# A change to a kernel

A Trainium2 kernel in raw Bass. Each change is traced through the code before it is run; then its result is given, and at the end why.

## The inputs

From the reference program:

~~~python
kernel_name = 'mk_vit_tower_d2_tok_img1024_r4_8d6f5a'
~~~

The reference program's inputs, by name, type and shape:

~~~text
x: float32 [32, 96, 96, 3]
L0_tok_W_proj: float32 [256, 768]
L0_tok_b_proj: float32 [256]
L0_tok_pos_emb: float32 [36, 256]
L0_attn_Wq: float32 [256, 256]
L0_attn_bq: float32 [256]
L0_attn_Wk: float32 [256, 256]
L0_attn_bk: float32 [256]
L0_attn_Wv: float32 [256, 256]
L0_attn_bv: float32 [256]
L0_attn_Wo: float32 [256, 256]
L0_attn_bo: float32 [256]
L0_ffn_base_w: float32 [256, 256]
L0_ffn_base_b: float32 [256]
L0_ffn_lora_A: float32 [256, 8]
L0_ffn_lora_B: float32 [8, 8, 256]
L0_ffn_router_w: float32 [8, 256]
L0_ffn_router_b: float32 [8]
L1_attn_Qw: float32 [256, 256]
L1_attn_Kw: float32 [256, 256]
L1_attn_Vw: float32 [256, 256]
L1_ffn_W_r: float32 [256, 256]
L1_ffn_W_k: float32 [256, 256]
L1_ffn_W_v: float32 [256, 256]
L1_ffn_mu_r: float32 [256]
L1_ffn_mu_k: float32 [256]
~~~

## The kernel

This version passes the check below. Parts that the changes do not touch are left out, as marked.

~~~python
from contextlib import ExitStack
import concourse.bass as bass
from concourse import mybir
F32 = mybir.dt.float32
BF16 = mybir.dt.bfloat16
F32R = mybir.dt.float32r
ALU = mybir.AluOpType
ACT = mybir.ActivationFunctionType
AX = mybir.AxisListType.X
P = 128
B, HW, C = 32, 96, 3
PATCH = 16
GRID = HW // PATCH
NTOK = GRID * GRID
PD = PATCH * PATCH * C
KC = PD // P
E = 256
KT = E // P
NH, DH = 16, 16
HPT = P // DH
NE, R = 8, 8
LORA_SCALING = 16.0 / R
LN_EPS = 1e-5
DEN_EPS = 1e-6
STEP_IMGS = 8
STEPS = B // STEP_IMGS
STOK = STEP_IMGS * NTOK
IMGS = [3, 3, 2]
U = len(IMGS)
T = [n * NTOK for n in IMGS]
OFF = [0, T[0], T[0] + T[1]]
TMAX = max(T)
NEG = -1e30
FB = 5
PE_BODY = """
    B_tr1.0 F_k0 F_k1 F_q0 B_tr1.1 F_q1 B_tr1.2 B_ffn0 B_ffn1 B_ffn2 P_tok0 B_z0 B_z1 F_v0 B_lora0
    B_lora1 F_v1 P_tok1 B_z2 F_v2 B_lora2 B_tr2.0 F_sc0 B_tr2.1 B_atv0 B_tr2.2 B_atv1 B_sc0 B_atv2
    B_sc1 B_pt0 B_sc2 F_sc1 B_pv0 B_pt1 B_pt2 P_tok2 B_pv1 B_pv2 F_den0 F_den1 F_sc2 B_tr3.0 P_tr0.0
    F_sc3 B_tr3.1 F_av0 F_sc4 B_tr3.2 B_rk0 B_rk1 B_rk2 B_out0 B_out1 F_wo0 F_sc5 F_av1 B_out2
    P_tr0.1 F_wo1 F_av2 P_tr0.2 F_wo2
"""
ACT_BODY = """
    B_ct1.0 B_ct1.1 P_x0 B_ct1.2 F_k0 F_k1 B_ffn0 P_x1 B_ffn1 F_q0 B_z0 B_ffn2 B_z1 F_q1 F_spr0 P_x2
    B_z2 B_ap2.0 B_ap2.1 B_ct2.0 B_ct2.1 B_ap2.2 B_atv0 B_ct2.2 F_spr1 B_atv1 B_sc0 B_atv2 B_pt0
    B_sc1 B_sc2 B_pt1 B_pt2 B_ap3.0 P_ap0.0 B_ct3.0 B_ap3.1 B_ct3.1 B_ap3.2 B_ct3.2 P_ct0.0 B_rk0
    B_rk1 P_ap0.1 B_rk2 F_ap1.0 P_ct0.1 P_ap0.2 P_ct0.2 F_ap1.1 F_ap1.2
"""
DVE_BODY = """
    B_ffn0 B_h2a0 B_lmax0 F_k0 B_lsub0 B_ffn1 B_lmax1 B_lsub1 B_lrec0 B_ffn2 B_gate0 B_lmax2 B_lrec1
    B_h2a1 B_gate1 B_z0 B_z1 B_lsub2 F_k1 F_q0 B_lrec2 P_tok0 B_h2a2 B_gate2 P_st0.0 B_lora0 B_z2
    B_st2.0 B_lora1 B_mv2.0 B_ve2.0 F_v0 B_st2.1 F_cum0 B_mv2.1 B_ve2.1 F_v1 B_lora2 B_st2.2 B_mv2.2
    B_ve2.2 F_q1 P_tok1 F_sc0 B_sc0 F_cum1 P_mv0.0 B_smax0 B_nmax0 P_st0.1 B_sc1 B_prec0 P_mv0.1
    B_smax1 B_nmax1 B_sc2 B_smax2 F_v2 B_nmax2 F_sc1 B_prec1 B_pv0 P_ve0.0 B_st3.0 B_mv3.0 B_prec2
# ... lines 54 to 58 left out
POOL_BODY = """
# ... lines 60 to 63 left out
def vit_tower_kernel(nc, a):
    out = a["out"].rearrange("b n e -> (b n) e")
    ctx = ExitStack()
    with ctx:
        def sb(name, shape, dt=F32):
            return ctx.enter_context(nc.sbuf_tensor(name, shape, dt))
        def sem(name):
            return ctx.enter_context(nc.semaphore(name))
        bank = [ctx.enter_context(nc.psum_tensor(f"bank{k}", [P, 512], F32)) for k in range(8)]
        names = ["L0_attn_Wk", "L0_attn_Wv", "L0_attn_Wq", "L0_attn_Wo",
                 "L1_attn_Qw", "L1_attn_Kw", "L1_attn_Vw", "L1_ffn_W_r", "L1_ffn_W_k", "L1_ffn_W_v"]
        wp_hi, wp_lo = sb("wp_hi", [P, KC, E], F32R), sb("wp_lo", [P, KC, E], F32R)
        WP_HALVES = [slice(0, KC // 2), slice(KC // 2, KC)]
        SPLIT = names[:3]
        w_hi = {n: sb(n + "_hi", [P, KT, E], F32R) for n in SPLIT}
        w_lo = {n: sb(n + "_lo", [P, KT, E], F32R) for n in SPLIT}
        wT = {n: sb(n + "_T", [P, KT, E]) for n in names[3:]}
        NCAT = E + NE + R
        wcat = sb("wcat", [P, KT, NCAT])
        G = sb("G", [P, KT, E])
        loraB = sb("loraB", [P, E])
        ident = sb("ident", [P, P])
        pos = sb("pos", [TMAX, E])
        bproj = sb("bproj", [TMAX, E])
        bv = sb("bv", [TMAX, E])
        bo = sb("bo", [TMAX, E])
        baseb = sb("baseb", [TMAX, E])
        routb = sb("routb", [TMAX, NE])
        bq = sb("bq", [P, KT])
        bk = sb("bk", [P, KT])
        bq1 = sb("bq1", [P, KT])
        bk1 = sb("bk1", [P, KT])
        nbq = sb("nbq", [P, KT])
        nbk = sb("nbk", [P, KT])
        mur = sb("mur", [P, KT])
        muk = sb("muk", [P, KT])
        mask01 = sb("mask01", [TMAX, TMAX])
        maskadd = sb("maskadd", [TMAX, TMAX])
        headmask = sb("headmask", [P, HPT])
        blockones = sb("blockones", [P, P])
        restart = sb("restart", [P, STOK])
        mhalf = sb("mhalf", [TMAX, 1])
        xT = sb("xT", [P, KC, STOK])
        x_hi, x_lo = sb("x_hi", [P, KC, STOK], F32R), sb("x_lo", [P, KC, STOK], F32R)
        xn0_hi, xn0_lo = sb("xn0_hi", [P, KT, STOK], F32R), sb("xn0_lo", [P, KT, STOK], F32R)
        hF = sb("hF", [TMAX, U, E])
        hbo = sb("hbo", [TMAX, U, E])
        kT = sb("kT", [P, KT, STOK])
        qT = sb("qT", [P, KT, STOK])
        qexp = sb("qexp", [P, KT, HPT, STOK])
        vpad = sb("vpad", [TMAX, U, NH // 2, 2, 2, DH])
        kcum = sb("kcum", [P, KT, STOK])
        kmin = kcum
        qk = sb("qk", [P, KT, STOK])
        qmin = qk
        rden = sb("rden", [P, KT, STOK])
        S = sb("S", [P, U, NH, TMAX])
        staged = S[:, :, :, :].rearrange("p u h t -> p (u h t)")
        wp_raw = staged[:, 0:KC * E].rearrange("p (c e) -> p c e", c=KC)
        w_raw = {n: staged[:, (KC + KT * j) * E:(KC + KT * (j + 1)) * E].rearrange("p (k e) -> p k e", k=KT)
                 for j, n in enumerate(SPLIT)}
        attnT = sb("attnT", [P, U, KT, TMAX])
        hB = sb("hB", [TMAX, U, E])
        hbb = sb("hbb", [TMAX, U, E])
        logit = sb("logit", [TMAX, U, NE])
        lmax = sb("lmax", [TMAX, U])
        lsub = sb("lsub", [TMAX, U, NE])
        lexp = sb("lexp", [TMAX, U, NE])
        lsum = sb("lsum", [TMAX, U])
        lrec = sb("lrec", [TMAX, U])
        gate = sb("gate", [TMAX, U, NE], BF16)
        mid = sb("mid", [TMAX, U, R])
        z = sb("z", [TMAX, U, P])
        zT = sb("zT", [P, U, TMAX])
        at = sb("at", [P, U, KT, TMAX])
        v1 = sb("v1", [TMAX, U, E])
        sm = sb("sm", [TMAX, U, TMAX])
        smax = sb("smax", [TMAX, U])
        nmax = sb("nmax", [TMAX, U])
        prob = sb("prob", [TMAX, U, TMAX])
        psm = sb("psm", [TMAX, U])
        prec = sb("prec", [TMAX, U])
# ... lines 146 to 154 left out
        xn_back = sb("xn_back", [TMAX, U, E])
        xnT_back = sb("xnT_back", [P, KT, STOK])
        class LN:
            def __init__(self, n):
# ... lines 159 to 163 left out
                self.rs = sb(f"ln{n}_rs", [TMAX, U])
                self.xn = xn_back if n else sb("xn_front", [TMAX, U, E])
                self.xnT = xnT_back if n else None
                self.stats_done = sem(f"ln{n}_stats_done")
                self.var_done = sem(f"ln{n}_var_done")
# ... lines 169 to 174 left out
        s = {n: sem(n) for n in [
            "wp_hi_ready", "wp_lo_ready", "w_hi_ready", "w_lo_ready", "cat_loaded", "lora_loaded", "pos_loaded", "bproj_loaded", "rows_loaded", "vecs_loaded",
            "const_step", "ident_ready", "masks_ready", "zeros_ready", "pos_ready", "bias1_ready",
            "g_mm", "g_ready", "wv_halved",
            "x_hi_ready", "x_lo_ready", "xn0_lo_ready", "tok_mm", "hF_ready", "k_mm", "k_min", "k_exp", "kT_ready",
            "q_mm", "q_min", "q_exp", "qT_ready", "v_mm", "vpad_ready", "qexp_ready", "qexp_pool", "kcum_ready",
            "qk_ready", "den_mm", "den_floor", "rden_ready", "s_mm", "s_masked", "av_mm", "attnT_ready",
            "wo_mm", "hbo_ready", "h1_ready",
            "ffn_mm", "logit_ready", "lmax_ready", "lsub_ready", "lexp_ready", "lrec_ready", "gate_ready",
# ... lines 184 to 192 left out
        TOK_BANK, K_BANK, Q_BANK, V_BANK, S_BANK, AV_BANK, WO_BANK = 0, [1, 2], [3, 4], [1, 2, 3], [1, 2], 3, 4
        DEN_BANK = [4, 3]
        def tr(n, u):
            b = TOK_BANK if n == 0 else FB + u
            return bank[b][:, 0:KT * T[u]].rearrange("p (k t) -> p k t", k=KT)
        block = ctx.enter_context(nc.Block())
        AHEAD = {"P": 1, "F": 0, "B": -1}
        def run(eng, steps, body, first={}):
            body = body.split()
            def turn(i, kinds):
                for name in body:
                    if name[0] in kinds:
                        j = i + AHEAD[name[0]]
                        if isinstance(j, int) and j == 0 and name in first:
                            first[name]()
                        steps[name[:-1].rstrip(".")](j, int(name[-1]))
# ... lines 209 to 215 left out
        def _(sp):
            def load_x(i, u):
                sp.dma_start(xT[:, :, OFF[u]:OFF[u] + T[u]],
                             a["x"][bass.ds(i * P, P), :, OFF[u]:OFF[u] + T[u]]).then_inc(x_loaded[u], 16)
            def load_w(n, dst, signal):
                sp.dma_start(dst, a[n].rearrange("(t p) n -> p t n", p=P)).then_inc(signal, 16)
            def row(dst, n, signal="rows_loaded"):
                v = a[n].rearrange("(o n) -> o n", o=1)
                sp.dma_start(dst, v.to_broadcast([TMAX, v.shape[1]])).then_inc(s[signal], 16)
            for j, h in enumerate(WP_HALVES):
                sp.dma_start(wp_raw[:, h, :], a["L0_tok_W_proj"].rearrange("(t p) n -> p t n", p=P)[:, h, :]
# ... lines 227 to 245 left out
                load_w(n, wT[n][:, :, :], w_loaded[n])
            def store(i):
                for u in range(U):
                    sp.wait_ge(s["out_ready"], U * i + u + 1)
                    sp.dma_start(out[bass.ds(i * STOK + OFF[u], T[u]), :],
                                 o_sb[0:T[u], u, :]).then_inc(out_stored[u], 16)
            def fetch(i):
                for u in range(U):
                    sp.wait_ge(s["x_lo_ready"], U * (i - 1) + u + 1)
                    load_x(i, u)
            fetch(1)
            with sp.Fori(1, STEPS - 1) as i:
                fetch(i + 1)
                store(i - 1)
            store(STEPS - 2)
            store(STEPS - 1)
            for u in range(U):
                sp.wait_ge(out_stored[u], 16 * STEPS + 1)
        @block.gpsimd
        def _(pool):
            nc.gpsimd.memset(ident[:, :], 0.0).then_inc(s["const_step"], 1)
            pool.wait_ge(s["const_step"], 1)
            nc.gpsimd.affine_select(ident[:, :], ident[:, :], pattern=[[-1, P]], compare_op=ALU.not_equal,
                                    fill=1.0, base=0, channel_multiplier=1).then_inc(s["ident_ready"], 1)
            c = [1]
            def link(ins):
                ins.then_inc(s["const_step"], 1)
                c[0] += 1
                pool.wait_ge(s["const_step"], c[0])
            nc.gpsimd.memset(mhalf[:, :], -0.5)
            nc.gpsimd.memset(mask01[:, :], 1.0)
            nc.gpsimd.memset(maskadd[:, :], 0.0)
            nc.gpsimd.memset(headmask[:, :], 1.0)
            link(nc.gpsimd.memset(blockones[:, :], 1.0))
            m01 = mask01[:, :].rearrange("p (b t) -> p b t", b=3)
            mad = maskadd[:, :].rearrange("p (b t) -> p b t", b=3)
            bl = blockones[:, :].rearrange("p (h d) -> p h d", h=HPT)
            hd = headmask[:, :]
            nc.gpsimd.affine_select(m01, m01, pattern=[[NTOK, 3], [1, NTOK]], compare_op=ALU.is_ge, fill=0.0,
                                    base=0, channel_multiplier=-1)
            nc.gpsimd.affine_select(mad, mad, pattern=[[-NTOK, 3], [-1, NTOK]], compare_op=ALU.is_ge, fill=NEG,
                                    base=0, channel_multiplier=1)
            nc.gpsimd.affine_select(hd, hd, pattern=[[-DH, HPT]], compare_op=ALU.is_ge, fill=0.0,
                                    base=0, channel_multiplier=1)
            link(nc.gpsimd.affine_select(bl, bl, pattern=[[-DH, HPT], [0, DH]], compare_op=ALU.is_ge, fill=0.0,
                                         base=0, channel_multiplier=1))
            nc.gpsimd.affine_select(m01, m01, pattern=[[-NTOK, 3], [0, NTOK]], compare_op=ALU.is_ge, fill=0.0,
                                    base=0, channel_multiplier=1)
            nc.gpsimd.affine_select(mad, mad, pattern=[[NTOK, 3], [0, NTOK]], compare_op=ALU.is_ge, fill=NEG,
                                    base=NTOK - 1, channel_multiplier=-1)
            nc.gpsimd.affine_select(hd, hd, pattern=[[DH, HPT]], compare_op=ALU.is_ge, fill=0.0,
                                    base=DH - 1, channel_multiplier=-1)
            nc.gpsimd.affine_select(bl, bl, pattern=[[DH, HPT], [0, DH]], compare_op=ALU.is_ge, fill=0.0,
                                    base=DH - 1, channel_multiplier=-1).then_inc(s["masks_ready"], 1)
            pool.wait_ge(s["pos_loaded"], 48)
            pool.wait_ge(s["bproj_loaded"], 16)
            nc.gpsimd.tensor_tensor(pos[:, :], pos[:, :], bproj[:, :], ALU.add).then_inc(s["pos_ready"], 1)
            def rstd(n, i, u):
                L, t, c = ln[n], T[u], U * i + u + 1
                pool.wait_ge(L.pre_done, c)
                nc.gpsimd.tensor_tensor(L.rs[0:t, u:u + 1], L.ve[0:t, u:u + 1], mhalf[0:t, :],
                                        ALU.pow).then_inc(L.rstd_done, 1)
                pool.wait_ge(L.rstd_done, 2 * U * i + 2 * u + 1)
                nc.gpsimd.tensor_tensor(L.nb[0:t, u:u + 1], L.nm[0:t, u:u + 1], L.rs[0:t, u:u + 1],
                                        ALU.mult).then_inc(L.rstd_done, 1)
            def f_x(i, u):
                if isinstance(i, int) and i == 0:
                    return
                o, t = OFF[u], T[u]
                pool.wait_ge(s["x_hi_ready"], U * i + u + 1)
                nc.gpsimd.tensor_tensor(x_lo[:, :, o:o + t], xT[:, :, o:o + t], x_hi[:, :, o:o + t].bitcast(F32),
                                        ALU.subtract).then_inc(s["x_lo_ready"], 1)
            def f_hbo(i, u):
                pool.wait_ge(s["hF_ready"], U * i + u + 1)
                if not (isinstance(i, int) and i == 0):
                    pool.wait_ge(s["h1_ready"], U * (i - 1) + u + 1)
                if isinstance(i, int) and i == 0 and u == 0:
                    pool.wait_ge(s["rows_loaded"], 16 * 4)
                nc.gpsimd.tensor_tensor(hbo[0:T[u], u, :], hF[0:T[u], u, :], bo[0:T[u], :],
                                        ALU.add).then_inc(s["hbo_ready"], 1)
            def f_hbb(i, u):
                pool.wait_ge(s["h1_ready"], U * i + u + 1)
                nc.gpsimd.tensor_tensor(hbb[0:T[u], u, :], hB[0:T[u], u, :], baseb[0:T[u], :],
                                        ALU.add).then_inc(s["hbb_ready"], 1)
            def b_xd(i, u):
                n = IMGS[u]
                pool.wait_ge(ln[3].xnT_ready, KT * (U * i + u + 1))
                for k in range(KT):
                    ins = nc.gpsimd.tensor_tensor(xd[:, u, k, 0:T[u]].rearrange("p (b t) -> p b t", b=n),
                                                  xs[:, u, k, 0:n, 1:NTOK + 1], xs[:, u, k, 0:n, 0:NTOK],
                                                  ALU.subtract)
                ins.then_inc(s["xd_ready"], 1)
            def spread(i, j):
                u, ft = j // KT, j % KT
                o, t = OFF[u], T[u]
                pool.wait_ge(s["qT_ready"], KT * i + ft + 1)
                nc.gpsimd.tensor_tensor(
                    qexp[:, ft, :, o:o + t], qT[:, ft:ft + 1, o:o + t].to_broadcast([P, HPT, t]),
                    headmask[:, :].rearrange("p (h o) -> p h o", o=1).to_broadcast([P, HPT, t]),
                    ALU.mult).then_inc(s["qexp_pool"], 1)
            def f_qk(i, ft):
                pool.wait_ge(s["qT_ready"], KT * i + ft + 1)
                pool.wait_ge(s["kcum_ready"], KT * i + ft + 1)
                nc.gpsimd.tensor_tensor(qk[:, ft, :], qT[:, ft, :], kcum[:, ft, :],
                                        ALU.mult).then_inc(s["qk_ready"], 1)
            def b_out(i, u):
                t = T[u]
                pool.wait_ge(s["rkv_ready"], U * i + u + 1)
                pool.wait_ge(out_stored[u], 16 * i + 1)
                nc.gpsimd.tensor_tensor(o_sb[0:t, u, :], rkv[0:t, u, :], hB[0:t, u, :],
                                        ALU.add).then_inc(s["out_ready"], 1)
            run(pool, {"F_qk": f_qk, "B_out": b_out, "P_x": f_x, "F_hbo": f_hbo, "F_hbb": f_hbb, "F_spread": spread, "B_xd": b_xd,
                       "P_rs0": lambda i, u: rstd(0, i, u), "F_rs1": lambda i, u: rstd(1, i, u),
                       "B_rs2": lambda i, u: rstd(2, i, u), "B_rs3": lambda i, u: rstd(3, i, u)},
                POOL_BODY)
        @block.tensor
        def _(pe):
            def w_g():
                qw, kw = wT["L1_attn_Qw"], wT["L1_attn_Kw"]
                pe.wait_ge(w_loaded["L1_attn_Qw"], 16)
                pe.wait_ge(w_loaded["L1_attn_Kw"], 16)
                for ft in range(KT):
                    for dt in range(KT):
                        ins = nc.tensor.matmul(bank[7][:, ft * E:(ft + 1) * E], qw[:, dt, ft * P:(ft + 1) * P],
                                               kw[:, dt, :], start=(dt == 0), stop=(dt == KT - 1))
                ins.then_inc(s["g_mm"], 1)
                for n in names[6:-1]:
                    pe.wait_ge(w_loaded[n], 16)
                pe.wait_ge(s["cat_loaded"], 16)
                pe.wait_ge(s["lora_loaded"], 16)
                pe.wait_ge(s["zeros_ready"], 1)
                pe.wait_ge(s["g_ready"], 1)
                pe.wait_ge(s["wv_halved"], 1)
            def product3(out_ap, pairs):
                terms = [(a[x], b[y]) for a, b in pairs for x, y in ((0, 0), (0, 1), (1, 0))]
                for n, (lhs, rhs) in enumerate(terms):
                    ins = nc.tensor.matmul(out_ap, lhs, rhs, start=(n == 0), stop=(n == len(terms) - 1))
                return ins
            def f_tok(i, u):
                o, t = OFF[u], T[u]
                if isinstance(i, int) and i == 0:
                    pe.wait_ge(s["wp_hi_ready"], len(WP_HALVES))
# ... lines 388 to 397 left out
            def turn_ln(n):
                def step(i, u):
                    pe.wait_ge(ln[n].xn_done, U * i + u + 1)
                    if n == 0:
                        if u:
                            pe.wait_ge(s["xn0_lo_ready"], U * i + u)
                        else:
                            pe.wait_ge(s["hF_ready"], U * i + U)
                    for k in range(KT):
                        ins = nc.tensor.transpose(tr(n, u)[:, k, :], ln[n].xn[0:T[u], u, k * P:(k + 1) * P],
                                                  ident[0:T[u], 0:T[u]])
                    ins.then_inc(ln[n].turned, 1)
                return step
            def wide(w, ft, b, done):
                product3(bank[b][:, 0:STOK],
                         [((w_hi[w][:, k, ft * P:(ft + 1) * P], w_lo[w][:, k, ft * P:(ft + 1) * P]),
                           (xn0_hi[:, k, :], xn0_lo[:, k, :])) for k in range(KT)]).then_inc(s[done], 1)
            def f_k(i, ft):
                if ft == 0:
                    pe.wait_ge(ln[0].xnT_ready, U * i + U)
                    pe.wait_ge(s["xn0_lo_ready"], U * i + U)
                    if isinstance(i, int) and i == 0:
                        pe.wait_ge(s["w_hi_ready"], len(SPLIT))
                        pe.wait_ge(s["w_lo_ready"], len(SPLIT))
                wide("L0_attn_Wk", ft, K_BANK[ft], "k_mm")
            def f_v(i, u):
                o, t, w = OFF[u], T[u], "L0_attn_Wv"
                pe.wait_ge(s["kT_ready" if u < KT else "qT_ready"], KT * i + (u % KT) + 1)
                product3(bank[V_BANK[u]][0:t, 0:E],
                         [((xn0_hi[:, k, o:o + t], xn0_lo[:, k, o:o + t]), (w_hi[w][:, k, :], w_lo[w][:, k, :]))
                          for k in range(KT)]).then_inc(s["v_mm"], 1)
            def f_q(i, ft):
                if ft == 1 and not (isinstance(i, int) and i == 0):
                    pe.wait_ge(s["h1_ready"], U * i)
                wide("L0_attn_Wq", ft, Q_BANK[ft], "q_mm")
            def f_sc(i, ju):
                u, ft = ju // KT, ju % KT
                if u == 0:
                    pe.wait_ge(s["qexp_ready"], KT * i + ft + 1)
                else:
                    pe.wait_ge(s["qexp_pool"], KT * (U - 1) * i + ju - KT + 1)
                for half in range(2):
                    j = 2 * ju + half
                    if j == 0:
                        pe.wait_ge(s["kT_ready"], KT * i + KT)
                    if j < 2:
                        pe.wait_ge(s["vpad_ready"], U * i + j + 1)
                    else:
                        pe.wait_ge(s["s_masked"], 12 * i + j - 1)
                    nc.tensor.matmul(
                        bank[S_BANK[j % 2]][0:T[u], 0:4 * T[u]].rearrange("p (h t) -> p h t", h=4),
                        kT[:, ft, OFF[u]:OFF[u] + T[u]],
                        qexp[:, ft, 4 * half:4 * half + 4, OFF[u]:OFF[u] + T[u]],
                        start=True, stop=True).then_inc(s["s_mm"], 1)
            def f_den(i, ft):
                pe.wait_ge(s["qk_ready"], KT * i + ft + 1)
                if ft == 1:
                    pe.wait_ge(s["vpad_ready"], U * i + U)
                nc.tensor.matmul(bank[DEN_BANK[ft]][:, 0:STOK], blockones[:, :], qk[:, ft, :],
                                 start=True, stop=True).then_inc(s["den_mm"], 1)
            def f_av(i, u):
                pe.wait_ge(s["s_masked"], 12 * i + 4 * u + 4)
                if u == 0:
                    pe.wait_ge(s["den_floor"], KT * i + KT)
                else:
                    pe.wait_ge(s["attnT_ready"], U * i + u)
                for ft in range(KT):
                    for e in range(2):
                        for r in range(4):
                            pair = 4 * ft + r
                            ins = nc.tensor.matmul(
                                bank[AV_BANK][32 * r:32 * r + 32, ft * T[u]:(ft + 1) * T[u]],
                                vpad[0:T[u], u, pair, e, :, :].rearrange("p a d -> p (a d)"),
                                S[0:T[u], u, 2 * pair + e, 0:T[u]], start=(e == 0), stop=(e == 1),
                                tile_position=(0, 32 * r))
                ins.then_inc(s["av_mm"], 1)
            def project(b, t, lhs, w, done):
                for k in range(KT):
                    ins = nc.tensor.matmul(bank[b][0:t, 0:w.shape[2]], lhs(k), w[:, k, :],
                                           start=(k == 0), stop=(k == KT - 1))
                ins.then_inc(s[done], 1)
            def f_wo(i, u):
                pe.wait_ge(s["attnT_ready"], U * i + u + 1)
                if u == 0:
                    if isinstance(i, int) and i == 0:
                        pe.wait_ge(w_loaded["L0_attn_Wo"], 16)
                else:
                    pe.wait_ge(s["h1_ready"], U * i + u)
                project(WO_BANK, T[u], lambda k: attnT[:, u, k, 0:T[u]], wT["L0_attn_Wo"], "wo_mm")
            def b_ffn(i, u):
                pe.wait_ge(ln[1].xnT_ready, U * i + u + 1)
                project(FB + u, T[u], lambda k: ln[1].xnT[:, k, OFF[u]:OFF[u] + T[u]], wcat, "ffn_mm")
            def b_z(i, u):
                pe.wait_ge(s["z_ready"], U * i + u + 1)
                pe.wait_ge(s["h2a_ready"], U * i + u + 1)
                nc.tensor.transpose(bank[FB + u][:, 0:T[u]], z[0:T[u], u, :],
                                    ident[0:T[u], 0:T[u]]).then_inc(s["z_turned"], 1)
            def b_lora(i, u):
                pe.wait_ge(s["zT_ready"], U * i + u + 1)
                nc.tensor.matmul(bank[FB + u][0:T[u], 0:E], zT[:, u, 0:T[u]], loraB[:, :],
                                 start=True, stop=True).then_inc(s["lora_mm"], 1)
            def b_atv(i, u):
                pe.wait_ge(ln[2].xnT_ready, U * i + u + 1)
                for ft in range(KT):
                    for k in range(KT):
                        nc.tensor.matmul(bank[FB + u][:, ft * T[u]:(ft + 1) * T[u]],
                                         G[:, k, ft * P:(ft + 1) * P], ln[2].xnT[:, k, OFF[u]:OFF[u] + T[u]],
                                         start=(k == 0), stop=(k == KT - 1))
                for k in range(KT):
                    ins = nc.tensor.matmul(bank[FB + u][0:T[u], E:2 * E], ln[2].xnT[:, k, OFF[u]:OFF[u] + T[u]],
                                           wT["L1_attn_Vw"][:, k, :], start=(k == 0), stop=(k == KT - 1))
                ins.then_inc(s["atv_mm"], 1)
            def b_sc(i, u):
                pe.wait_ge(s["at_ready"], U * i + u + 1)
                pe.wait_ge(s["v1_ready"], U * i + u + 1)
                for k in range(KT):
                    ins = nc.tensor.matmul(bank[FB + u][0:T[u], 0:T[u]], at[:, u, k, 0:T[u]],
                                           ln[2].xnT[:, k, OFF[u]:OFF[u] + T[u]],
                                           start=(k == 0), stop=(k == KT - 1))
                ins.then_inc(s["sc_mm"], 1)
            def b_pt(i, u):
                pe.wait_ge(s["prob_ready"], U * i + u + 1)
                nc.tensor.transpose(bank[FB + u][0:T[u], 0:T[u]], prob[0:T[u], u, 0:T[u]],
                                    ident[0:T[u], 0:T[u]]).then_inc(s["prob_turned"], 1)
            def b_pv(i, u):
                pe.wait_ge(s["probT_ready"], U * i + u + 1)
                nc.tensor.matmul(bank[FB + u][0:T[u], 0:E], probT[0:T[u], u, 0:T[u]], v1[0:T[u], u, :],
                                 start=True, stop=True).then_inc(s["pv_mm"], 1)
            def b_rk(i, u):
                pe.wait_ge(s["xr_ready"], U * i + u + 1)
                for k in range(KT):
                    nc.tensor.matmul(bank[FB + u][0:T[u], 0:E], xr[:, u, k, 0:T[u]],
                                     wT["L1_ffn_W_r"][:, k, :], start=(k == 0), stop=(k == KT - 1))
                pe.wait_ge(s["xk_ready"], U * i + u + 1)
                for ft in range(KT):
                    for k in range(KT):
                        ins = nc.tensor.matmul(bank[FB + u][:, E + ft * T[u]:E + (ft + 1) * T[u]],
                                               wT["L1_ffn_W_k"][:, k, ft * P:(ft + 1) * P],
                                               xk[:, u, k, 0:T[u]], start=(k == 0), stop=(k == KT - 1))
                ins.then_inc(s["rk_mm"], 1)
            def b_out(i, u):
                pe.wait_ge(s["kact_ready"], U * i + u + 1)
                pe.wait_ge(s["rt_ready"], U * i + u + 1)
                project(FB + u, T[u], lambda k: kact[:, u, k, 0:T[u]], wT["L1_ffn_W_v"], "kv_mm")
# ... lines 542 to 548 left out
        def _(act):
            def copy(dst, src):
                return nc.scalar.activation(dst, src, ACT.Copy)
            def w_g():
                act.wait_ge(s["g_mm"], 1)
                copy(G[:, :, :], bank[7][:, :].rearrange("p (k e) -> p k e", k=KT)).then_inc(s["g_ready"], 1)
                wv = wT["L1_ffn_W_v"]
                act.wait_ge(w_loaded["L1_ffn_W_v"], 16)
                nc.scalar.activation(wv[:, :, :], wv[:, :, :], ACT.Copy, scale=0.5).then_inc(s["wv_halved"], 1)
            def f_x(i, u):
                o, t = OFF[u], T[u]
                act.wait_ge(x_loaded[u], 16 * i + 16)
                copy(x_hi[:, :, o:o + t], xT[:, :, o:o + t]).then_inc(s["x_hi_ready"], 1)
            def f_x_later(i, u):
                if not (isinstance(i, int) and i == 0):
                    f_x(i, u)
            def apply_ln(n, h):
                def step(i, u):
                    L, t = ln[n], T[u]
                    act.wait_ge(L.rstd_done, 2 * (U * i + u + 1))
                    nc.scalar.activation(L.xn[0:t, u, :], h[0:t, u, :], ACT.Identity, bias=L.nb[0:t, u:u + 1],
                                         scale=L.rs[0:t, u:u + 1]).then_inc(L.xn_done, 1)
                return step
            def take_turned(n):
                def step(i, u):
                    act.wait_ge(ln[n].turned, U * i + u + 1)
                    if n == 0:
                        if not (isinstance(i, int) and i == 0):
                            act.wait_ge(s["v_mm"], U * i)
                        copy(xn0_hi[:, :, OFF[u]:OFF[u] + T[u]], tr(n, u)).then_inc(ln[n].xnT_ready, 1)
                    elif n == 3:
                        for k in range(KT):
                            copy(xs[:, u, k, 0:IMGS[u], 1:NTOK + 1],
                                 tr(n, u)[:, k, :].rearrange("p (b t) -> p b t", b=IMGS[u])
                                 ).then_inc(ln[n].xnT_ready, 1)
                    else:
                        copy(ln[n].xnT[:, :, OFF[u]:OFF[u] + T[u]], tr(n, u)).then_inc(ln[n].xnT_ready, 1)
                return step
            def feature_exp(name, banks, nbias, dst):
                def step(i, ft):
                    act.wait_ge(s[f"{name}_mm"], KT * i + ft + 1)
                    nc.scalar.activation(dst[:, ft, :], bank[banks[ft]][:, 0:STOK], ACT.Relu,
                                         bias=nbias[:, ft:ft + 1], scale=-1.0).then_inc(s[f"{name}_min"], 1)
                    act.wait_ge(s[f"{name}_min"], KT * i + ft + 1)
                    nc.scalar.activation(dst[:, ft, :], dst[:, ft, :], ACT.Exp, scale=-1.0
                                         ).then_inc(s[f"{name}_exp"], 1)
                return step
            def f_spread(i, ft):
                t = T[0]
                act.wait_ge(s["qT_ready"], KT * i + ft + 1)
                for h in range(HPT):
                    ins = nc.scalar.activation(qexp[:, ft, h, 0:t], qT[:, ft, 0:t], ACT.Copy,
                                               scale=headmask[:, h:h + 1])
                ins.then_inc(s["qexp_ready"], 1)
            def b_ffn(i, u):
                t = T[u]
                act.wait_ge(s["lsub_ready"], U * i + u + 1)
                nc.scalar.activation(lexp[0:t, u, :], lsub[0:t, u, :], ACT.Exp,
                                     accum_out=lsum[0:t, u:u + 1]).then_inc(s["lexp_ready"], 1)
            def b_z(i, u):
                act.wait_ge(s["z_turned"], U * i + u + 1)
                copy(zT[:, u, 0:T[u]], bank[FB + u][:, 0:T[u]]).then_inc(s["zT_ready"], 1)
            def b_atv(i, u):
                t = T[u]
                act.wait_ge(s["atv_mm"], U * i + u + 1)
                copy(at[:, u, :, 0:t], bank[FB + u][:, 0:KT * t].rearrange("p (k t) -> p k t", k=KT)
                     ).then_inc(s["at_ready"], 1)
                copy(v1[0:t, u, :], bank[FB + u][0:t, E:2 * E]).then_inc(s["v1_ready"], 1)
            def b_sc(i, u):
                t = T[u]
                act.wait_ge(s["nmax_ready"], U * i + u + 1)
                nc.scalar.activation(prob[0:t, u, 0:t], sm[0:t, u, 0:t], ACT.Exp, bias=nmax[0:t, u:u + 1],
                                     scale=float(E) ** -0.5, accum_out=psm[0:t, u:u + 1]
                                     ).then_inc(s["prob_ready"], 1)
            def b_pt(i, u):
                act.wait_ge(s["prob_turned"], U * i + u + 1)
                copy(probT[0:T[u], u, 0:T[u]], bank[FB + u][0:T[u], 0:T[u]]).then_inc(s["probT_ready"], 1)
            def b_rk(i, u):
                t = T[u]
                act.wait_ge(s["rk_mm"], U * i + u + 1)
                nc.scalar.activation(kact[:, u, :, 0:t],
                                     bank[FB + u][:, E:E + KT * t].rearrange("p (k t) -> p k t", k=KT),
                                     ACT.Relu).then_inc(s["krelu_ready"], 1)
                nc.scalar.activation(rt[0:t, u, :], bank[FB + u][0:t, 0:E], ACT.Tanh, scale=0.5
                                     ).then_inc(s["rt_ready"], 1)
                act.wait_ge(s["krelu_ready"], U * i + u + 1)
                nc.scalar.activation(kact[:, u, :, 0:t], kact[:, u, :, 0:t], ACT.Square
                                     ).then_inc(s["kact_ready"], 1)
# ... lines 637 to 644 left out
            run(act, {"P_x": f_x_later, "P_ap0": apply_ln(0, hF), "P_ct0": take_turned(0),
# ... lines 646 to 649 left out
                      "B_ct3": take_turned(3), "B_rk": b_rk}, ACT_BODY,
                {"F_k0": lambda: act.wait_ge(s["bias1_ready"], 1), "F_spr0": lambda: act.wait_ge(s["masks_ready"], 1),
                 "F_ap1.0": w_g})
        @block.vector
        def _(dve):
# ... lines 655 to 668 left out
            for u in range(U):
                o, t = OFF[u], T[u]
                dve.wait_ge(s["x_hi_ready"], u + 1)
                nc.vector.tensor_tensor(x_lo[:, :, o:o + t], xT[:, :, o:o + t], x_hi[:, :, o:o + t].bitcast(F32),
                                        ALU.subtract).then_inc(s["x_lo_ready"], 1)
            dve.wait_ge(s["pos_ready"], 1)
            def w_split():
# ... lines 676 to 679 left out
                dve.wait_ge(s["vecs_loaded"], 64)
                nc.vector.tensor_scalar(bk1[:, :], bk[:, :], 1.0, None, ALU.add)
                nc.vector.tensor_scalar(nbk[:, :], bk[:, :], -1.0, None, ALU.mult)
                nc.vector.tensor_scalar(nbq[:, :], bq[:, :], -1.0, None, ALU.mult)
                nc.vector.tensor_scalar(bq1[:, :], bq[:, :], 1.0, None, ALU.add).then_inc(s["bias1_ready"], 1)
                dve.wait_ge(s["bias1_ready"], 1)
                dve.wait_ge(s["zeros_ready"], 2)
                dve.wait_ge(s["rows_loaded"], 16 * 4)
                dve.wait_ge(s["masks_ready"], 1)
            def stats(n, h, h_ready):
                def step(i, u):
                    L, t = ln[n], T[u]
                    dve.wait_ge(h_ready, U * i + u + 1)
                    nc.vector.bn_stats(L.st[0:t, u, :], h[0:t, u, :]).then_inc(L.stats_done, 1)
                return step
            def mean_var(n):
                def step(i, u):
                    L, t = ln[n], T[u]
                    dve.wait_ge(s["pos_ready"], 1)
                    dve.wait_ge(L.stats_done, U * i + u + 1)
                    nc.vector.bn_aggr(L.mv[0:t, u, :], L.st[0:t, u, :]).then_inc(L.var_done, 1)
                return step
            def var_eps(n):
                def step(i, u):
                    L, t = ln[n], T[u]
                    dve.wait_ge(L.var_done, U * i + u + 1)
                    nc.vector.tensor_scalar(L.ve[0:t, u:u + 1], L.mv[0:t, u, 1:2], LN_EPS, None, ALU.add)
                    nc.vector.tensor_scalar(L.nm[0:t, u:u + 1], L.mv[0:t, u, 0:1], -1.0, None,
                                            ALU.mult).then_inc(L.pre_done, 1)
                return step
            def f_tok(i, u):
                t = T[u]
                dve.wait_ge(s["tok_mm"], U * i + u + 1)
                if not (isinstance(i, int) and i == 0):
                    dve.wait_ge(s["hbo_ready"], U * (i - 1) + u + 1)
                nc.vector.tensor_tensor(hF[0:t, u, :], bank[TOK_BANK][0:t, 0:E], pos[0:t, :],
                                        ALU.add).then_inc(s["hF_ready"], 1)
            def f_tr(i, u):
                o, t = OFF[u], T[u]
                dve.wait_ge(ln[0].xnT_ready, U * i + u + 1)
                nc.vector.tensor_tensor(xn0_lo[:, :, o:o + t], tr(0, u), xn0_hi[:, :, o:o + t].bitcast(F32),
                                        ALU.subtract).then_inc(s["xn0_lo_ready"], 1)
            def feature(name, banks, bias1, src, dst):
                def step(i, ft):
                    dve.wait_ge(s[f"{name}_exp"], KT * i + ft + 1)
                    nc.vector.scalar_tensor_tensor(out=dst[:, ft, :], in0=bank[banks[ft]][:, 0:STOK],
                                                   scalar=bias1[:, ft:ft + 1], in1=src[:, ft, :],
                                                   op0=ALU.add, op1=ALU.max).then_inc(s[f"{name}T_ready"], 1)
                return step
            feature_k = feature("k", K_BANK, bk1, kmin, kT)
            feature_q = feature("q", Q_BANK, bq1, qmin, qT)
            def f_v(i, u):
                t, b = T[u], V_BANK[u]
                dve.wait_ge(s["v_mm"], U * i + u + 1)
                for e in range(2):
                    ins = nc.vector.tensor_tensor(
                        vpad[0:t, u, :, e, e, :],
                        bank[b][0:t, 0:E].rearrange("p (j e d) -> p j e d", e=2, d=DH)[:, :, e, :],
                        bv[0:t, :].rearrange("p (j e d) -> p j e d", e=2, d=DH)[:, :, e, :], ALU.add)
                ins.then_inc(s["vpad_ready"], 1)
            def f_cum(i, ft):
                dve.wait_ge(s["kT_ready"], KT * i + ft + 1)
                nc.vector.tensor_tensor_scan(kcum[:, ft, :], restart[:, :], kT[:, ft, :], 0.0,
                                             ALU.mult, ALU.add).then_inc(s["kcum_ready"], 1)
            def f_sc(i, ju):
                u = ju // KT
                t = T[u]
                for half in range(2):
                    j = 2 * ju + half
                    j4 = j - 4 * u
                    dve.wait_ge(s["s_mm"], 12 * i + j + 1)
                    nc.vector.tensor_tensor(
                        S[0:t, u, 4 * j4:4 * j4 + 4, 0:t],
                        bank[S_BANK[j % 2]][0:t, 0:4 * t].rearrange("p (h t) -> p h t", h=4),
                        mask01[0:t, 0:t].rearrange("p (o t) -> p o t", o=1).to_broadcast([t, 4, t]),
                        ALU.mult).then_inc(s["s_masked"], 1)
            def f_fl(i, ft):
                dve.wait_ge(s["den_mm"], KT * i + ft + 1)
                nc.vector.tensor_scalar(rden[:, ft, :], bank[DEN_BANK[ft]][:, 0:STOK], DEN_EPS, None,
                                        ALU.max).then_inc(s["den_floor"], 1)
            def f_rc(i, ft):
                dve.wait_ge(s["den_floor"], KT * i + ft + 1)
                nc.vector.reciprocal(rden[:, ft, :], rden[:, ft, :]).then_inc(s["rden_ready"], 1)
            def f_av(i, u):
                o, t = OFF[u], T[u]
                dve.wait_ge(s["rden_ready"], KT * i + KT)
                dve.wait_ge(s["av_mm"], U * i + u + 1)
                nc.vector.tensor_tensor(attnT[:, u, :, 0:t],
                                        bank[AV_BANK][:, 0:KT * t].rearrange("p (k t) -> p k t", k=KT),
                                        rden[:, :, o:o + t], ALU.mult).then_inc(s["attnT_ready"], 1)
            def f_wo(i, u):
                t = T[u]
                dve.wait_ge(s["wo_mm"], U * i + u + 1)
                dve.wait_ge(s["hbo_ready"], U * i + u + 1)
                if not (isinstance(i, int) and i == 0):
                    dve.wait_ge(s["out_ready"], U * (i - 1) + u + 1)
                nc.vector.tensor_tensor(hB[0:t, u, :], bank[WO_BANK][0:t, 0:E], hbo[0:t, u, :],
                                        ALU.add).then_inc(s["h1_ready"], 1)
            def b_ffn(i, u):
                t, b, c = T[u], FB + u, U * i + u + 1
                dve.wait_ge(s["ffn_mm"], c)
                nc.vector.tensor_tensor(logit[0:t, u, :], bank[b][0:t, E:E + NE], routb[0:t, :],
                                        ALU.add).then_inc(s["logit_ready"], 1)
                nc.vector.tensor_scalar(mid[0:t, u, :], bank[b][0:t, E + NE:NCAT], LORA_SCALING, None,
                                        ALU.mult).then_inc(s["mid_ready"], 1)
            def b_lmax(i, u):
                t, c = T[u], U * i + u + 1
                dve.wait_ge(s["logit_ready"], c)
                nc.vector.tensor_reduce(lmax[0:t, u:u + 1], logit[0:t, u, :], AX, ALU.max
                                        ).then_inc(s["lmax_ready"], 1)
            def b_lsub(i, u):
                t, c = T[u], U * i + u + 1
                dve.wait_ge(s["lmax_ready"], c)
                nc.vector.tensor_scalar(lsub[0:t, u, :], logit[0:t, u, :], lmax[0:t, u:u + 1], None,
                                        ALU.subtract).then_inc(s["lsub_ready"], 1)
            def b_h2a(i, u):
                t, b, c = T[u], FB + u, U * i + u + 1
                dve.wait_ge(s["hbb_ready"], c)
                dve.wait_ge(s["ffn_mm"], c)
                nc.vector.tensor_tensor(hB[0:t, u, :], bank[b][0:t, 0:E], hbb[0:t, u, :],
                                        ALU.add).then_inc(s["h2a_ready"], 1)
            def b_lrec(i, u):
                t, c = T[u], U * i + u + 1
                dve.wait_ge(s["lexp_ready"], c)
                nc.vector.reciprocal(lrec[0:t, u:u + 1], lsum[0:t, u:u + 1]).then_inc(s["lrec_ready"], 1)
            def b_gate(i, u):
                t, c = T[u], U * i + u + 1
                dve.wait_ge(s["lrec_ready"], c)
                nc.vector.tensor_scalar(gate[0:t, u, :], lexp[0:t, u, :], lrec[0:t, u:u + 1], None,
                                        ALU.mult).then_inc(s["gate_ready"], 1)
            def b_z(i, u):
                t, c = T[u], U * i + u + 1
                dve.wait_ge(s["gate_ready"], c)
                dve.wait_ge(s["mid_ready"], c)
                nc.vector.tensor_tensor(
                    z[0:t, u, 0:NE * R].rearrange("p (e r) -> p e r", e=NE),
                    gate[0:t, u, :].rearrange("p (e o) -> p e o", o=1).to_broadcast([t, NE, R]),
                    mid[0:t, u:u + 1, :].to_broadcast([t, NE, R]), ALU.mult).then_inc(s["z_ready"], 1)
            def b_lora(i, u):
                t, c = T[u], U * i + u + 1
                dve.wait_ge(s["lora_mm"], c)
                dve.wait_ge(s["h2a_ready"], c)
                nc.vector.tensor_tensor(hB[0:t, u, :], bank[FB + u][0:t, 0:E], hB[0:t, u, :],
                                        ALU.add).then_inc(s["h2_ready"], 1)
            def b_sc(i, u):
                t, c = T[u], U * i + u + 1
                dve.wait_ge(s["sc_mm"], c)
                nc.vector.tensor_tensor(sm[0:t, u, 0:t], bank[FB + u][0:t, 0:t], maskadd[0:t, 0:t],
                                        ALU.add).then_inc(s["sm_ready"], 1)
            def b_smax(i, u):
                t, c = T[u], U * i + u + 1
                dve.wait_ge(s["sm_ready"], c)
                nc.vector.tensor_reduce(smax[0:t, u:u + 1], sm[0:t, u, 0:t], AX, ALU.max
                                        ).then_inc(s["smax_ready"], 1)
            def b_nmax(i, u):
                t, c = T[u], U * i + u + 1
                dve.wait_ge(s["smax_ready"], c)
                nc.vector.tensor_scalar(nmax[0:t, u:u + 1], smax[0:t, u:u + 1], -float(E) ** -0.5, None,
                                        ALU.mult).then_inc(s["nmax_ready"], 1)
            def b_prec(i, u):
                t, c = T[u], U * i + u + 1
                dve.wait_ge(s["prob_ready"], c)
                nc.vector.reciprocal(prec[0:t, u:u + 1], psm[0:t, u:u + 1]).then_inc(s["prec_ready"], 1)
            def b_pv(i, u):
                t, c = T[u], U * i + u + 1
                dve.wait_ge(s["prec_ready"], c)
                dve.wait_ge(s["pv_mm"], c)
                nc.vector.scalar_tensor_tensor(out=hB[0:t, u, :], in0=bank[FB + u][0:t, 0:E],
                                               scalar=prec[0:t, u:u + 1], in1=hB[0:t, u, :],
                                               op0=ALU.mult, op1=ALU.add).then_inc(s["h3_ready"], 1)
            def mix(name, dst, mu):
                def step(i, u):
                    n = IMGS[u]
                    dve.wait_ge(s["xd_ready"], U * i + u + 1)
                    for k in range(KT):
                        ins = nc.vector.scalar_tensor_tensor(
                            out=dst[:, u, k, 0:T[u]].rearrange("p (b t) -> p b t", b=n),
                            in0=xd[:, u, k, 0:T[u]].rearrange("p (b t) -> p b t", b=n), scalar=mu[:, k:k + 1],
                            in1=xs[:, u, k, 0:n, 0:NTOK], op0=ALU.mult, op1=ALU.add)
                    ins.then_inc(s[name], 1)
                return step
            def b_rkv(i, u):
                t, c = T[u], U * i + u + 1
                dve.wait_ge(s["kv_mm"], c)
                dve.wait_ge(s["rt_ready"], c)
                nc.vector.scalar_tensor_tensor(out=rkv[0:t, u, :], in0=rt[0:t, u, :], scalar=1.0,
                                               in1=bank[FB + u][0:t, 0:E], op0=ALU.add, op1=ALU.mult
                                               ).then_inc(s["rkv_ready"], 1)
            run(dve, {"P_tok": f_tok, "P_lo": f_tr, "F_v": f_v, "F_k": feature_k, "F_cum": f_cum,
# ... lines 869 to 879 left out
def kernel(**inputs):
# ... lines 881 to 885 left out
    x = host["x"].reshape(B, GRID, PATCH, GRID, PATCH, C).transpose(0, 1, 3, 2, 4, 5)
    x = x.reshape(STEPS, STOK, KC, P).transpose(0, 3, 2, 1).reshape(STEPS * P, KC, STOK)
    laid = {"x": x}
    for n in ("L0_tok_W_proj", "L0_attn_Wk", "L0_attn_Wv", "L0_attn_Wq", "L0_attn_Wo", "L1_attn_Qw", "L1_attn_Kw",
# ... lines 890 to 899 left out
    for name, v in laid.items():
        v = _np.ascontiguousarray(v)
        arrays[f"in_{name}_dram"] = v
        args[name] = nc.dram_tensor(f"in_{name}_dram", v.shape, _mybir.dt.from_np(v.dtype), kind="ExternalInput").ap()
    args["out"] = nc.dram_tensor("out_0_dram", (B, NTOK, E), F32, kind="ExternalOutput").ap()
# ... lines 905 to 908 left out
~~~

## The check

Each version is built for the chip and then run in the instruction-level simulator with its race detector on. The run must end, and the outputs must be finite and agree with the reference within bounds. A version can fail by a data race, a semaphore race, a deadlock, NaN or inf, wrong values, a read of memory that it has not written, or a refusal by the build. The simulator fills memory that was never written with NaN and refuses most reads of bytes that still belong to an earlier tile. The race detector takes semaphore waits and drains, with what follows from them, as order. Queue order serves between TensorE's matmuls and transposes, except in the row-tile case below; on another engine it does not order a compute instruction's write after an earlier compute instruction's read, whatever the distance. It also counts as data races, when nothing orders them, two engines on one PSUM bank and 32-partition quadrant, reads included; two matmuls from different row tiles of one tiling mode into one bank and quadrant; and two Pool instructions in which different Q7 cores both read or both write the same 16 partitions, the cores being counted from each operand's start partition. A wait on an engine's compute instruction covers its earlier compute instructions. Most reads of SBUF or PSUM bytes last written under another tensor's name are refused, padding included.

## Change 1, to the kernel above

~~~diff
--- before.py
+++ after.py
@@ -18,6 +18,8 @@
 KT = E // P
 NH, DH = 16, 16
 HPT = P // DH
+ROWS = 64
+HPR = ROWS // DH
 NE, R = 8, 8
 LORA_SCALING = 16.0 / R
 LN_EPS = 1e-5
@@ -99,7 +101,7 @@
         muk = sb("muk", [P, KT])
         mask01 = sb("mask01", [TMAX, TMAX])
         maskadd = sb("maskadd", [TMAX, TMAX])
-        headmask = sb("headmask", [P, HPT])
+        headmask = sb("headmask", [P, HPR])
         blockones = sb("blockones", [P, P])
         restart = sb("restart", [P, STOK])
         mhalf = sb("mhalf", [TMAX, 1])
@@ -110,7 +112,7 @@
         hbo = sb("hbo", [TMAX, U, E])
         kT = sb("kT", [P, KT, STOK])
         qT = sb("qT", [P, KT, STOK])
-        qexp = sb("qexp", [P, KT, HPT, STOK])
+        qexp = sb("qexp", [P, KT, HPR, STOK])
         vpad = sb("vpad", [TMAX, U, NH // 2, 2, 2, DH])
         kcum = sb("kcum", [P, KT, STOK])
         kmin = kcum
@@ -285,16 +287,20 @@
                                     base=0, channel_multiplier=-1)
             nc.gpsimd.affine_select(mad, mad, pattern=[[-NTOK, 3], [-1, NTOK]], compare_op=ALU.is_ge, fill=NEG,
                                     base=0, channel_multiplier=1)
-            nc.gpsimd.affine_select(hd, hd, pattern=[[-DH, HPT]], compare_op=ALU.is_ge, fill=0.0,
-                                    base=0, channel_multiplier=1)
+            for r in range(P // ROWS):
+                nc.gpsimd.affine_select(hd[r * ROWS:(r + 1) * ROWS, :], hd[r * ROWS:(r + 1) * ROWS, :],
+                                        pattern=[[-DH, HPR]], compare_op=ALU.is_ge, fill=0.0,
+                                        base=0, channel_multiplier=1)
             link(nc.gpsimd.affine_select(bl, bl, pattern=[[-DH, HPT], [0, DH]], compare_op=ALU.is_ge, fill=0.0,
                                          base=0, channel_multiplier=1))
             nc.gpsimd.affine_select(m01, m01, pattern=[[-NTOK, 3], [0, NTOK]], compare_op=ALU.is_ge, fill=0.0,
                                     base=0, channel_multiplier=1)
             nc.gpsimd.affine_select(mad, mad, pattern=[[NTOK, 3], [0, NTOK]], compare_op=ALU.is_ge, fill=NEG,
                                     base=NTOK - 1, channel_multiplier=-1)
-            nc.gpsimd.affine_select(hd, hd, pattern=[[DH, HPT]], compare_op=ALU.is_ge, fill=0.0,
-                                    base=DH - 1, channel_multiplier=-1)
+            for r in range(P // ROWS):
+                nc.gpsimd.affine_select(hd[r * ROWS:(r + 1) * ROWS, :], hd[r * ROWS:(r + 1) * ROWS, :],
+                                        pattern=[[DH, HPR]], compare_op=ALU.is_ge, fill=0.0,
+                                        base=DH - 1, channel_multiplier=-1)
             nc.gpsimd.affine_select(bl, bl, pattern=[[DH, HPT], [0, DH]], compare_op=ALU.is_ge, fill=0.0,
                                     base=DH - 1, channel_multiplier=-1).then_inc(s["masks_ready"], 1)
             pool.wait_ge(s["pos_loaded"], 48)
@@ -340,8 +346,8 @@
                 o, t = OFF[u], T[u]
                 pool.wait_ge(s["qT_ready"], KT * i + ft + 1)
                 nc.gpsimd.tensor_tensor(
-                    qexp[:, ft, :, o:o + t], qT[:, ft:ft + 1, o:o + t].to_broadcast([P, HPT, t]),
-                    headmask[:, :].rearrange("p (h o) -> p h o", o=1).to_broadcast([P, HPT, t]),
+                    qexp[:, ft, :, o:o + t], qT[:, ft:ft + 1, o:o + t].to_broadcast([P, HPR, t]),
+                    headmask[:, :].rearrange("p (h o) -> p h o", o=1).to_broadcast([P, HPR, t]),
                     ALU.mult).then_inc(s["qexp_pool"], 1)
             def f_qk(i, ft):
                 pool.wait_ge(s["qT_ready"], KT * i + ft + 1)
@@ -436,18 +442,17 @@
                     pe.wait_ge(s["qexp_ready"], KT * i + ft + 1)
                 else:
                     pe.wait_ge(s["qexp_pool"], KT * (U - 1) * i + ju - KT + 1)
+                if ju == 0:
+                    pe.wait_ge(s["kT_ready"], KT * i + KT)
+                    pe.wait_ge(s["vpad_ready"], U * i + 2)
+                else:
+                    pe.wait_ge(s["s_masked"], 12 * i + 2 * ju)
                 for half in range(2):
                     j = 2 * ju + half
-                    if j == 0:
-                        pe.wait_ge(s["kT_ready"], KT * i + KT)
-                    if j < 2:
-                        pe.wait_ge(s["vpad_ready"], U * i + j + 1)
-                    else:
-                        pe.wait_ge(s["s_masked"], 12 * i + j - 1)
                     nc.tensor.matmul(
                         bank[S_BANK[j % 2]][0:T[u], 0:4 * T[u]].rearrange("p (h t) -> p h t", h=4),
-                        kT[:, ft, OFF[u]:OFF[u] + T[u]],
-                        qexp[:, ft, 4 * half:4 * half + 4, OFF[u]:OFF[u] + T[u]],
+                        kT[ROWS * half:ROWS * (half + 1), ft, OFF[u]:OFF[u] + T[u]],
+                        qexp[ROWS * half:ROWS * (half + 1), ft, :, OFF[u]:OFF[u] + T[u]],
                         start=True, stop=True).then_inc(s["s_mm"], 1)
             def f_den(i, ft):
                 pe.wait_ge(s["qk_ready"], KT * i + ft + 1)
@@ -596,7 +601,7 @@
             def f_spread(i, ft):
                 t = T[0]
                 act.wait_ge(s["qT_ready"], KT * i + ft + 1)
-                for h in range(HPT):
+                for h in range(HPR):
                     ins = nc.scalar.activation(qexp[:, ft, h, 0:t], qT[:, ft, 0:t], ACT.Copy,
                                                scale=headmask[:, h:h + 1])
                 ins.then_inc(s["qexp_ready"], 1)
~~~

### Trace

**Step 1. The hunks.**
- Constants: `ROWS = 64`, `HPR = 4`.
- `headmask` shrinks from [128, 8] to [128, 4].
- `qexp` shrinks from [128, 2, 8, 288] to [128, 2, 4, 288].
- First `hd` select on Pool becomes two selects, partitions 0:64 and 64:128, pattern `[[-16, 4]]`.
- Second `hd` select is split the same way, pattern `[[16, 4]]`, base 15.
- Pool `spread`: broadcast count 4 instead of 8; touches `qexp`, `qT`, `headmask`, `qexp_pool`.
- PE `f_sc`: waits on `kT_ready`, `vpad_ready`, `s_masked` move ahead of the `half` loop; operands become 64-partition slices; banks 1 and 2, `s_mm`.
- ScalarE `f_spread`: 4 activations instead of 8; `qexp_ready`.

**Step 2. Space.** `qexp` falls from 2·8·288·4 = 18432 to 9216 bytes per partition, `headmask` from 32 to 16. Nothing grows.

**Step 3. Values of `headmask`.** The old first select keeps 1 where p − 16h ≥ 0, the second where 15 − p + 16h ≥ 0, so head h owns rows 16h..16h+15. The new code needs q = p mod 64, with q − 16h ≥ 0 and 15 − q + 16h ≥ 0 for h = 0..3.

For r = 0, q = p and columns 0..3 equal the old ones. For r = 1 the operand starts at partition 64 with `base=0`. Does `channel_multiplier` count from the operand's start partition or from partition 0? If from the start, row 64 gives q = 0 (column 0) and row 127 gives q = 63 (column 3), which is the needed mask. If from partition 0, row 64 gives 15 − 64 + 16h < 0 for every h ≤ 3, the upper half is all zero and heads 4..7 of each `ft` get zero scores. The Trainium skill does not say for this instruction. The nearest fact, in the Trainium skill's "DVE: scalar operands, raw-bit mode, write accounting and state across instructions", is that VectorE channels are counted from each instruction's start partition; that is another engine. The check also counts Q7 cores from each operand's start partition. Both point to the relative count without proving it. The question stays open, leaning to the right mask.

**Step 4. Pool ordering of the four `hd` selects.** With cores counted from the operand's start, the memset of `headmask[:, :]` writes partitions 64..79 from core 4, while the r = 1 select reads and writes them from core 0. Is that pair ordered? `link(nc.gpsimd.memset(blockones[:, :], 1.0))` increments `const_step` to 2 and Pool waits for 2; a wait covers the engine's earlier instructions, so the memset is done.

The r = 0 and r = 1 selects of one round touch disjoint partitions. Round one and round two are separated by `link(... bl ...)`, value 3. Neighbours `m01`, `mad`, `bl` are other tensors. Each select has input and output at the same start. These pairs close.

**Step 5. Readers of `headmask`.** ScalarE waits `masks_ready` ≥ 1 at the first `F_spr0`; the increment sits on the last `bl` select, issued after both second-round `hd` selects, so it covers them.

Pool `spread` reads `headmask[:, :]` from start 0: partitions 64..79 by core 4, where the second-round r = 1 select used core 0. This is a new cross-core pair; the Trainium skill's "GPSIMD Engine Reference" warns that consecutive Pool instructions are no barrier between cores. `spread` itself waits only `qT_ready`. Follow it back: `qT_ready` is raised by VectorE `feature_q`. `w_split` ends with `dve.wait_ge(s["masks_ready"], 1)`, beside the wait on `bias1_ready`, whose `bq1` `feature_q` consumes as scalar. So `w_split` precedes the first `feature_q` on VectorE; the line that calls it is left out. The chain is select → `masks_ready` → VectorE wait → `qT_ready` → Pool wait. Separately, `rstd` waits on Pool's own `L.rstd_done`, and step 0's `P_rs0` feeds the Q projection, so that wait precedes `spread` and covers all earlier Pool instructions. Ordered twice over.

**Step 6. The score arithmetic.** For `ft`, `half`: contraction over rows 64·half..64·half+63 of `kT[:, ft]` against `qexp[rows, ft, h, :]`, which is `qT` masked to rows 64·half+16h..+15. That is head 8·ft + 4·half + h. VectorE stores bank j into `S[.., 4*j4:4*j4+4, ..]` with j4 = 2·ft + half, heads 8·ft + 4·half onward. They match. The old form added zeros from the other rows; given the relative mask the sums are the same terms. Every partition of `qexp` is written: columns 0:108 by ScalarE, 108:216 and 216:288 by Pool.

**Step 7. Legality and row tiles.** Both operands start at partition 0 or 64, K = 64, M = 108 or 72, N = 432 or 288 ≤ 512. The Trainium skill's "TensorE: Matmul & The Clock Gate" allows tile rows at 0/32/64/96 matching the operands' start. No `tile_position` is passed; `f_av` passes one explicitly, and whether the builder derives row 64 is not printed. That is a small refusal risk.

Do two row tiles hit one bank? `j % 2 == half`, so row tile 0 always writes bank 1 and row tile 64 always bank 2. The other writers of these banks, `wide` and `f_v`, are full-row matmuls, a different tiling mode, and are held by waits below. No conflict arises.

**Step 8. The moved waits.** ju = 0, i = 0: `kT_ready` ≥ 2, `vpad_ready` ≥ 2. V_BANK[0] = 1 and V_BANK[1] = 2 are both evacuated before either matmul. Old: 1 for bank 1, 2 for bank 2; the new wait is stronger.

ju = 1: `s_masked` ≥ 2 means j = 0, 1 were read out of banks 1, 2. ju = 3, i = 1: 12 + 6 = 18 covers j = 4, 5. ju = 5, i = 3: 36 + 10 = 46 of a final 48. Each equals the old wait of half 1 (j − 1 = 2·ju).

Can the earlier wait deadlock? `s_masked` ≥ 12i + 2ju needs `s_mm` from steps ju − 1 and earlier, all issued before. VectorE's step `F_sc(ju−1)` does both halves with only `s_mm` waits. The old half-1 wait sat in the same PE step; the only event now held behind it is half 0's `s_mm` increment, consumed by VectorE `F_sc(ju)`, which follows `F_sc(ju−1)`, and in DVE_BODY `F_v1` precedes `F_sc0`. No cycle forms.

After the last pair, `F_k0` of the next step rewrites bank 1; `f_av(i, 2)` waited `s_masked` ≥ 12i + 12 earlier on PE. Closed.

**Step 9. Semaphore counts.** `s_mm` still gets two increments a step, `qexp_ready` one on the last activation, `qexp_pool` one per `spread`. With row tiles running together, can half 1 increment before half 0? The TensorE page cited in step 7 states matmuls complete in program order, so `s_mm` = j + 1 still names matmul j. The overwrite of `qexp` in the next step waits on `qT_ready`, which follows `q_mm` of a later matmul on PE and so covers the score reads.

**Step 10. Weighing.** No fault is certain. Possible ones, in the order met: a refusal over the row tile at 64; an absolute channel index, giving wrong values; a row-tile conflict, excluded by `S_BANK[j % 2]`. The riskiest new access is the half-1 matmul into bank 2 beside half 0, closed by `S_BANK[j % 2]`; for ju > 0, VectorE's earlier reads of both banks are closed by `pe.wait_ge(s["s_masked"], 12 * i + 2 * ju)`. The version is expected to pass.

Verdict before the run: it passes the check (chance of passing: 77 in 100).

### Result

The version failed with a data race.

~~~text
RaceCondition: Serialization hazard (Pool instruction with Q7 core 4 reading SBUF partitions 64-79 then Pool instruction with Q7 core 0 reading SBUF partitions 64-79): the earlier instruction is Pool instruction #14 and engine Pool is only synchronized with Pool instructions through #12 when the current instruction issues; two Q7 cores both reading, or both writing, the same 16 SBUF partitions at the same time can corrupt data and hang the Pool engine (seen on trn2 hardware). Make the Pool engine wait for the earlier instruction's completion before it issues the current one.
Earlier instruction:
I-187 :  PL TensorScalarAffineSelect out=[dt.float32@maskadd_set:[[108, 108], [1, 108]]] in=[R[Pool_val_-246811958_188], dt.float32@maskadd_set:[[108, 108], [1, 108]]] base=0 pattern=[[-36, 3], [-1, 36]] channel_multiplier=1 compare_op=AluOpType.is_ge fill_value=nan 
Current instruction:
I-191 :  PL TensorScalarAffineSelect out=[dt.float32@headmask_set+256:[[4, 64], [1, 4]]] in=[R[Pool_zero], dt.float32@headmask_set+256:[[4, 64], [1, 4]]] base=0 pattern=[[-16, 4]] channel_multiplier=1 compare_op=AluOpType.is_ge fill_value=nan 
~~~

## Trying a fix

The earlier instruction is the first maskadd select: it starts at partition 0, so core 4 reads partitions 64-79. The current one is the first r = 1 headmask select: it starts at 64, so core 0 reads the same partitions. The last wait before both is const_step 2, after the blockones memset. Step 4 dismissed this pair as other tensors, but the hazard concerns partitions. The added `for r in range(P // ROWS)` loops set it off; the same slip stands between each r = 1 select and the following bl select, and after the second mad select. A repair can order all these pairs or keep every Pool operand at start 0. Building eight columns with whole-height selects and adding columns 4..7 to 0..3 does the latter and also removes the open channel-index question.

~~~diff
--- before.py
+++ after.py
@@ -103,4 +103,5 @@
         maskadd = sb("maskadd", [TMAX, TMAX])
         headmask = sb("headmask", [P, HPR])
+        headraw = sb("headraw", [P, HPT])
         blockones = sb("blockones", [P, P])
         restart = sb("restart", [P, STOK])
@@ -278,18 +279,16 @@
             nc.gpsimd.memset(mask01[:, :], 1.0)
             nc.gpsimd.memset(maskadd[:, :], 0.0)
-            nc.gpsimd.memset(headmask[:, :], 1.0)
+            nc.gpsimd.memset(headraw[:, :], 1.0)
             link(nc.gpsimd.memset(blockones[:, :], 1.0))
             m01 = mask01[:, :].rearrange("p (b t) -> p b t", b=3)
             mad = maskadd[:, :].rearrange("p (b t) -> p b t", b=3)
             bl = blockones[:, :].rearrange("p (h d) -> p h d", h=HPT)
-            hd = headmask[:, :]
+            hd = headraw[:, :]
             nc.gpsimd.affine_select(m01, m01, pattern=[[NTOK, 3], [1, NTOK]], compare_op=ALU.is_ge, fill=0.0,
                                     base=0, channel_multiplier=-1)
             nc.gpsimd.affine_select(mad, mad, pattern=[[-NTOK, 3], [-1, NTOK]], compare_op=ALU.is_ge, fill=NEG,
                                     base=0, channel_multiplier=1)
-            for r in range(P // ROWS):
-                nc.gpsimd.affine_select(hd[r * ROWS:(r + 1) * ROWS, :], hd[r * ROWS:(r + 1) * ROWS, :],
-                                        pattern=[[-DH, HPR]], compare_op=ALU.is_ge, fill=0.0,
-                                        base=0, channel_multiplier=1)
+            nc.gpsimd.affine_select(hd, hd, pattern=[[-DH, HPT]], compare_op=ALU.is_ge, fill=0.0,
+                                    base=0, channel_multiplier=1)
             link(nc.gpsimd.affine_select(bl, bl, pattern=[[-DH, HPT], [0, DH]], compare_op=ALU.is_ge, fill=0.0,
                                          base=0, channel_multiplier=1))
@@ -298,10 +297,10 @@
             nc.gpsimd.affine_select(mad, mad, pattern=[[NTOK, 3], [0, NTOK]], compare_op=ALU.is_ge, fill=NEG,
                                     base=NTOK - 1, channel_multiplier=-1)
-            for r in range(P // ROWS):
-                nc.gpsimd.affine_select(hd[r * ROWS:(r + 1) * ROWS, :], hd[r * ROWS:(r + 1) * ROWS, :],
-                                        pattern=[[DH, HPR]], compare_op=ALU.is_ge, fill=0.0,
-                                        base=DH - 1, channel_multiplier=-1)
-            nc.gpsimd.affine_select(bl, bl, pattern=[[DH, HPT], [0, DH]], compare_op=ALU.is_ge, fill=0.0,
-                                    base=DH - 1, channel_multiplier=-1).then_inc(s["masks_ready"], 1)
+            nc.gpsimd.affine_select(hd, hd, pattern=[[DH, HPT]], compare_op=ALU.is_ge, fill=0.0,
+                                    base=DH - 1, channel_multiplier=-1)
+            link(nc.gpsimd.affine_select(bl, bl, pattern=[[DH, HPT], [0, DH]], compare_op=ALU.is_ge, fill=0.0,
+                                         base=DH - 1, channel_multiplier=-1))
+            nc.gpsimd.tensor_tensor(headmask[:, :], headraw[:, 0:HPR], headraw[:, HPR:HPT],
+                                    ALU.add).then_inc(s["masks_ready"], 1)
             pool.wait_ge(s["pos_loaded"], 48)
             pool.wait_ge(s["bproj_loaded"], 16)
~~~

All printed Pool operands start at partition 0 again, so each core keeps its own 16 partitions. The sum puts a one in column h at rows 16h..16h+15 and 64+16h..64+16h+15. The added link raises const_step to 4 before the add, and masks_ready follows it. headraw costs 32 bytes per partition, far below what qexp freed. The remaining risk is hidden behind the first fault: the row tiles at 0 and 64, their s_mm increments and the tile position without an explicit argument. Chance of passing: 77 in 100.

The patched version passed the check.

The run confirms that with every printed Pool select at partition 0 the check passes, row tiles at 0 and 64 included; the patched version was not run on a chip. It cures the fault, since no pair is left on different cores. It gives up building the four-column mask directly: it adds `headraw`, one `link` and one add. The score change is kept whole, and the printed lines show no other place to mend.

## Why change 1 failed

The rule comes from the check: two unordered Pool instructions may not both read, or both write, the same 16 partitions from different Q7 cores, with cores counted from each operand's start. It goes by partition, not by tensor. Before the change these selects all started at partition 0, so each group of 16 partitions stayed with one core and this rule asked for no wait between them.

The message reports corruption and hangs seen on trn2; this kernel was not run on a chip.

The trace in hindsight. Step 4 went wrong: "Neighbours `m01`, `mad`, `bl` are other tensors. … These pairs close." It assumed that a hazard needs shared bytes, although the same step had already placed the r = 1 select on core 0. The `m01` select before it conflicts by the same rule in both rounds; the message does not name it. Step 10's "No fault is certain" is therefore false.

The counts in steps 2, 6, 7 and 8 hold. Step 3's doubt over the channel index was not settled by a run: the patched version has no select starting at partition 64. Step 7's feared refusal did not occur: the failing version built, and the patched version keeps the new `f_sc` and passes.

To carry over. When a change gives a Pool instruction an operand that starts at a partition other than 0, compare it with every Pool instruction between the nearest waits on either side that cover Pool's own completions (a wait on a DMA semaphore such as `pos_loaded`, whose DMA was issued without waiting for Pool, does not order Pool instructions), by partition range and Q7 core, whatever tensor they touch.
